# A change to a kernel

A Trainium2 kernel in Tile for eight cores. Each change is traced through the code before it is run; then its result is given, and at the end why.

## The inputs

From the reference program:

~~~python
kernel_name = 'mk_seq_preln_d1_jaxref_r4_bb7288'
~~~

The reference program's inputs, by name, type and shape, before any split over the cores:

~~~text
L0_attn_x: bfloat16 [4, 1024, 256]
L0_attn_W_theta: bfloat16 [64, 256]
L0_attn_W_phi: bfloat16 [64, 256]
L0_attn_W_g: bfloat16 [256, 256]
L0_ffn_ln1_w: bfloat16 [256]
L0_ffn_ln2_w: bfloat16 [256]
L0_ffn_wqkv: bfloat16 [384, 256]
L0_ffn_wo: bfloat16 [256, 256]
L0_ffn_gate_w: bfloat16 [8, 256]
L0_ffn_w13: bfloat16 [8, 1024, 256]
L0_ffn_w2: bfloat16 [8, 256, 512]
~~~

## The kernel

This version passes the check below.

~~~python
from collections import deque
import ml_dtypes
import numpy as np
import concourse.bass as bass
from concourse import mybir
bf = mybir.dt.bfloat16
f16 = mybir.dt.float16
f32 = mybir.dt.float32
f32r = mybir.dt.float32r
u32 = mybir.dt.uint32
A = mybir.AluOpType
ACT = mybir.ActivationFunctionType
X = mybir.AxisListType.X
NEG = -1.0e30
NPBF = ml_dtypes.bfloat16
def input_shard_spec():
    return {"L0_attn_x": (("core_a", "core_b"), None, None)}
def _tables():
    inv = 1.0 / 10000.0 ** (np.arange(0, 16, 2, dtype=np.float32) / np.float32(16))
    fr = np.arange(1024, dtype=np.float32)[:, None] * inv[None, :].astype(np.float32)
    cos, sin = np.cos(fr), np.sin(fr)
    rope = np.concatenate([cos, cos, -sin, sin], -1).astype(np.float32)
    t = {}
    t["rope"] = rope.astype(np.float16)
    t["ident"] = np.eye(128, dtype=NPBF)
    identb = np.zeros((128, 4, 128), NPBF)
    maskb = np.zeros((128, 4, 128), NPBF)
    tri = np.where(np.arange(128)[None, :] > np.arange(128)[:, None], NEG, 0.0)
    for j in range(4):
        for b in range(4):
            for r in range(32):
                identb[32 * j + r, b, 32 * b + r] = 1
                maskb[32 * j + r, b, :] = tri[32 * b + r]
    t["identb"] = identb
    t["maskb"] = maskb
    t["mcol"] = np.stack([np.full((128, 1), -60000.0), np.zeros((128, 1))]).astype(np.float16)
    oh = np.zeros((8, 8, 128), np.float16)
    for e in range(8):
        oh[e, e, :] = 1
    t["oh"] = oh
    t["iota8"] = np.broadcast_to(np.arange(8, dtype=np.float32), (128, 8)).copy()
    return t
def kernel(tc, ins, outs):
    nc = tc.nc
    V, S, P, T, SP = nc.vector, nc.scalar, nc.gpsimd, nc.tensor, nc.sync
    ET = mybir.EngineType
    x = ins["L0_attn_x"]
    out = outs[0]
    tabs = {k: nc.inline_tensor(v, name="tab_" + k) for k, v in _tables().items()}
    pid = SP.partition_id()
    par = SP.snap(pid & 1)
    npar = SP.snap(1 - par)
    with tc.sbuf_pool(name="c", bufs=1) as c, tc.sbuf_pool(name="w", bufs=2) as wk, tc.psum_pool(
        name="sps", bufs=3
    ) as psps, tc.psum_pool(name="acc", bufs=3) as pacc, tc.psum_pool(name="ppv", bufs=1) as ppv, tc.psum_pool(
        name="ppy", bufs=1
    ) as ppy, tc.manual_schedule(engines={ET.PE, ET.Activation, ET.DVE}):
        def sps():
            return psps.tile([128, 512], f32, name="sps")
        def acc():
            return pacc.tile([128, 512], f32, name="acc")
        def acch(dt):
            return pacc.tile([128, 1024], dt, name="acc")
        def spsh(dt):
            return psps.tile([128, 1024], dt, name="sps")
        S.preload_act_table_set("natural_log_exp_and_others")
        eps = c.tile([128, 2], f32, name="eps")
        V.memset(eps[:, 0:1], 1e-5)
        V.memset(eps[:, 1:2], 1e-10)
        xt = c.tile([128, 8, 256], bf, name="xt")
        xv = x[0].rearrange("(i s p) f -> p s i f", s=2, p=128)
        SP.dma_start(out=xt[:, 0:4, :], in_=xv[:, bass.ds(par, 1), :, :])
        SP.dma_start(out=xt[:, 4:8, :], in_=xv[:, bass.ds(npar, 1), :, :])
        ident = c.tile([128, 128], bf, name="ident")
        S.dma_start(out=ident[:], in_=tabs["ident"][:])
        wt = c.tile([64, 256], bf, name="wt")
        wp = c.tile([64, 256], bf, name="wp")
        S.dma_start(out=wt[:], in_=ins["L0_attn_W_theta"][:, :])
        S.dma_start(out=wp[:], in_=ins["L0_attn_W_phi"][:, :])
        wgT = c.tile([128, 2, 256], bf, name="wgT")
        wqT0 = c.tile([128, 2, 384], bf, name="wqT0")
        for k in range(2):
            SP.dma_start_transpose(out=wgT[:, k, :], in_=ins["L0_attn_W_g"][:, k * 128 : k * 128 + 128])
        for k in range(2):
            SP.dma_start_transpose(out=wqT0[:, k, :], in_=ins["L0_ffn_wqkv"][:, k * 128 : k * 128 + 128])
        rope = c.tile([128, 8, 32], f16, name="rope")
        rv = tabs["rope"][:].rearrange("(i s p) f -> p s i f", s=2, p=128)
        SP.dma_start(out=rope[:, 0:4, :], in_=rv[:, bass.ds(par, 1), :, :])
        SP.dma_start(out=rope[:, 4:8, :], in_=rv[:, bass.ds(npar, 1), :, :])
        mcol = c.tile([128, 1], f16, name="mcol")
        SP.dma_start(out=mcol[:], in_=tabs["mcol"][:][bass.ds(par, 1), :, :].rearrange("a p o -> p (a o)"))
        lnw = c.tile([128, 2, 2], bf, name="lnw")
        with nc.allow_non_contiguous_dma(reason="tiny"):
            S.dma_start(out=lnw[:, 0, :], in_=ins["L0_ffn_ln1_w"][:].rearrange("(k p) -> p k", p=128))
            S.dma_start(out=lnw[:, 1, :], in_=ins["L0_ffn_ln2_w"][:].rearrange("(k p) -> p k", p=128))
        gate = c.tile([8, 256], bf, name="gate")
        S.dma_start(out=gate[:], in_=ins["L0_ffn_gate_w"][:, :])
        loaded = {}
        for k, shp, dt in (("identb", [128, 4, 128], bf), ("maskb", [128, 4, 128], bf),
                           ("oh", [8, 8, 128], f16), ("iota8", [128, 8], f32)):
            loaded[k] = c.tile(shp, dt, name=k)
            P.dma_start(out=loaded[k][:], in_=tabs[k][:])
        identb, maskb, oh, iota8 = (loaded[k] for k in ("identb", "maskb", "oh", "iota8"))
        woT = c.tile([128, 2, 256], bf, name="woT")
        w13T = c.tile([128, 8, 2, 1024], bf, name="w13T")
        w2T = c.tile([128, 4, 8, 256], bf, name="w2T")
        w2v = ins["L0_ffn_w2"].rearrange("e h f -> (e h) f")
        for k in range(2):
            SP.dma_start_transpose(out=woT[:, k, :], in_=ins["L0_ffn_wo"][:, k * 128 : k * 128 + 128])
        for e in range(8):
            for k in range(2):
                SP.dma_start_transpose(out=w13T[:, e, k, :], in_=ins["L0_ffn_w13"][e, :, k * 128 : k * 128 + 128])
        for ft in range(4):
            SP.dma_start_transpose(out=w2T[:, ft, :, :].rearrange("p e h -> p (e h)"), in_=w2v[:, ft * 128 : ft * 128 + 128])
        ident16 = c.tile([128, 128], f16, name="ident16")
        P.tensor_copy(ident16[:], ident[:])
        lnf = c.tile([128, 2, 2], f32, name="lnf")
        P.tensor_copy(lnf[:], lnw[:])
        Kp = c.tile([128, 12, 4, 32], f16, name="Kp")
        P.memset(Kp[:], 0.0)
        P.memset(Kp[:, :, :, 16:17], 1.0)
        Va = c.tile([128, 8, 4, 32], f16, name="Va")
        P.memset(Va[:], 0.0)
        P.memset(Va[:, :, :, 16:17], 1.0)
        Qp = c.tile([128, 4, 4, 4, 32], f16, name="Qp")
        P.memset(Qp[:], 0.0)
        P.memset(Qp[:, :, :, :, 17:18], 60.0)
        identf = c.tile([128, 128], f32, name="identf")
        P.tensor_copy(identf[:], ident[:])
        onesf = c.tile([4, 128], f32, name="onesf")
        P.memset(onesf[:], 1.0)
        mhalf = c.tile([128, 1], f32, name="mhalf")
        P.memset(mhalf[:], -0.5)
        st6 = c.tile([128, 8, 6], f32, name="st6")
        mv = c.tile([128, 8, 2], f32, name="mv")
        rstd = c.tile([128, 8], f32, name="rstd")
        xn = c.tile([128, 8, 256], f16, name="xn")
        AT = c.tile([128, 2, 256], f16, name="AT")
        pas = []
        for k in range(2):
            pa = acc()
            T.matmul(pa[:, 0:256], lhsT=wp[:, k * 128 : k * 128 + 128], rhs=wt[:], start=True, stop=True)
            pas.append(pa)
        for h in range(2):
            for t in range(4 * h, 4 * h + 4):
                V.bn_stats(st6[:, t, :], xt[:, t, :])
            for t in range(4 * h, 4 * h + 4):
                V.bn_aggr(mv[:, t, :], st6[:, t, :])
            hs = slice(4 * h, 4 * h + 4)
            S.activation(rstd[:, hs], mv[:, hs, 1], ACT.Ln, bias=eps[:, 0:1])
            S.activation(rstd[:, hs], rstd[:, hs], ACT.Exp, scale=-0.5)
            if h == 0:
                for k in range(2):
                    S.activation(AT[:, k, :], pas[k][:, 0:256], ACT.Copy, scale=64.0)
        for t in range(8):
            (P if t in (3, 7) else V).tensor_scalar(out=xn[:, t, :], in0=xt[:, t, :], scalar1=mv[:, t, 0:1], scalar2=rstd[:, t : t + 1],
                                                    op0=A.subtract, op1=A.mult)
        G16 = c.tile([128, 2, 256], f16, name="G16")
        pG = [sps(), sps()]
        xnT = c.tile([128, 2, 1024], f16, name="xnT")
        pxn = [acch(f16), acch(f16)]
        gorder = (0, 1, 2, 4, 5, 3, 6, 7)
        for n, t in enumerate(gorder):
            for k in range(2):
                T.matmul(pG[k][:, 0:256], lhsT=xn[:, t, k * 128 : k * 128 + 128], rhs=xn[:, t, :], start=n == 0, stop=n == 7)
        S.activation(G16[:, 0, :], pG[0][:, 0:256], ACT.Copy, scale=1.0 / 1024)
        V.tensor_scalar(out=G16[:, 1, :], in0=pG[1][:, 0:256], scalar1=1.0 / 1024, scalar2=None, op0=A.mult)
        for k in range(2):
            for t in range(4):
                T.transpose(pxn[k][:, t * 128 : t * 128 + 128], xn[:, t, k * 128 : k * 128 + 128], ident16[:])
        H16 = c.tile([128, 2, 256], f16, name="H16")
        phs = [sps(), sps()]
        for m in range(2):
            for k in range(2):
                T.matmul(phs[m][:, 0:256], lhsT=G16[:, k, m * 128 : m * 128 + 128], rhs=wgT[:, k, :], start=k == 0, stop=k == 1)
        for k in range(2):
            for t in range(4, 8):
                T.transpose(pxn[k][:, t * 128 : t * 128 + 128], xn[:, t, k * 128 : k * 128 + 128], ident16[:])
        S.copy(H16[:, 0, :], phs[0][:, 0:256])
        V.tensor_copy(H16[:, 1, :], phs[1][:, 0:256])
        M16 = c.tile([128, 2, 256], f16, name="M16")
        pms = [sps(), sps()]
        for m in range(2):
            for k in range(2):
                T.matmul(pms[m][:, 0:256], lhsT=AT[:, k, m * 128 : m * 128 + 128], rhs=H16[:, k, :], start=k == 0, stop=k == 1)
        V.tensor_copy(xnT[:, 0, :], pxn[0][:])
        S.copy(M16[:, 0, :], pms[0][:, 0:256])
        S.copy(M16[:, 1, :], pms[1][:, 0:256])
        V.tensor_copy(xnT[:, 1, :], pxn[1][:])
        x1o = c.tile([128, 4, 256], f32, name="x1o")
        yo = c.tile([128, 4, 256], f32, name="yo")
        st2 = c.tile([128, 8, 6], f32, name="st2")
        mv2 = c.tile([128, 8, 2], f32, name="mv2")
        sy = c.tile([128, 4], f32, name="sy")
        sh = c.tile([128, 8], f32, name="sh")
        nms = c.tile([128, 8], f32, name="nms")
        hq = c.tile([128, 8, 256], f16, name="hq")
        pxs = []
        for hf in range(4):
            px = (sps, acc, sps, acc)[hf]()
            pxs.append(px)
            for u in range(2):
                t = hf * 2 + u
                reg = px[:, u * 256 : u * 256 + 256]
                T.matmul(reg, lhsT=ident[:], rhs=xt[:, t, :], start=u == 0, stop=False, skip_group_check=True)
                for k in range(2):
                    T.matmul(reg, lhsT=xnT[:, k, t * 128 : t * 128 + 128], rhs=M16[:, k, :], start=False, stop=k == 1 and u == 1, skip_group_check=True)
        regs = [pxs[t // 2][:, (t % 2) * 256 : (t % 2) * 256 + 256] for t in range(8)]
        wqT = c.tile([128, 2, 384], f16, name="wqT")
        for h in range(2):
            for t in range(4 * h, 4 * h + 4):
                V.bn_stats(st2[:, t, :], regs[t])
            for t in range(4 * h, 4 * h + 4):
                V.bn_aggr(mv2[:, t, :], st2[:, t, :])
            hs = slice(4 * h, 4 * h + 4)
            S.activation(sh[:, hs], mv2[:, hs, 1], ACT.Ln, bias=eps[:, 1:2], scale=1.0 + 1e-5)
            S.activation(sh[:, hs], sh[:, hs], ACT.Exp, scale=-0.5)
            V.scalar_tensor_tensor(out=nms[:, hs], in0=mv2[:, hs, 0], scalar=-1.0, in1=sh[:, hs], op0=A.mult, op1=A.mult)
            for t in range(4 * h, 4 * h + 4):
                if t % 2:
                    V.tensor_scalar(out=hq[:, t, :], in0=regs[t], scalar1=mv2[:, t, 0:1], scalar2=sh[:, t : t + 1], op0=A.subtract, op1=A.mult)
                else:
                    S.activation(hq[:, t, :], regs[t], ACT.Identity, scale=sh[:, t : t + 1], bias=nms[:, t : t + 1])
            if h == 0:
                S.activation(sy[:], mv2[:, 0:4, 1], ACT.Ln, bias=eps[:, 0:1])
                S.activation(sy[:], sy[:], ACT.Exp, scale=-0.5)
                for t in range(0, 4, 2):
                    S.copy(x1o[:, t : t + 2, :].rearrange("p t f -> p (t f)"), pxs[t // 2][:])
        S.preload_act_table_set("exp_and_others")
        for t in range(4):
            P.tensor_scalar(out=yo[:, t, :], in0=x1o[:, t, :], scalar1=mv2[:, t, 0:1], scalar2=sy[:, t : t + 1], op0=A.subtract, op1=A.mult)
        for k in range(2):
            V.tensor_scalar(out=wqT[:, k, :], in0=wqT0[:, k, :], scalar1=lnf[:, 0, k : k + 1], scalar2=None, op0=A.mult)
        hT = c.tile([128, 2, 1024], f16, name="hT")
        for h in range(2):
            for k in range(2):
                pt = (spsh if h else acch)(f16)
                for t in range(4):
                    T.transpose(pt[:, t * 128 : t * 128 + 128], hq[:, 4 * h + t, k * 128 : k * 128 + 128], ident16[:])
                (S.copy if k else V.tensor_copy)(hT[:, k, h * 512 : h * 512 + 512], pt[:, 0:512])
        def qkv(t0):
            own = t0 < 4
            n = 384 if own else 128
            nh = (n - 64) // 16
            qk = wk.tile([128, 2, 20, 16], f16, name="qk")
            for u in range(2):
                t = t0 + u
                pq = (acc if u else sps)()
                for k in range(2):
                    T.matmul(pq[:, 0:n], lhsT=hT[:, k, t * 128 : t * 128 + 128], rhs=wqT[:, k, 384 - n : 384], start=k == 0, stop=k == 1)
                S.copy(qk[:, u, 0:nh, :], pq[:, 0 : n - 64].rearrange("p (h d) -> p h d", d=16))
                S.copy(Va[:, t, :, 0:16], pq[:, n - 64 : n].rearrange("p (j d) -> p j d", j=4))
            t1 = wk.tile([128, 2, 20, 16], f16, name="t1")
            t2 = wk.tile([128, 2, 20, 16], f16, name="t2")
            cosb = rope[:, t0 : t0 + 2, 0:16].unsqueeze(2).to_broadcast([128, 2, nh, 16])
            V.tensor_tensor(out=t1[:, :, 0:nh, :], in0=qk[:, :, 0:nh, :], in1=cosb, op=A.mult)
            for hf in range(2):
                sb_ = rope[:, t0 : t0 + 2, 16 + 8 * hf : 24 + 8 * hf].unsqueeze(2).to_broadcast([128, 2, nh, 8])
                V.tensor_tensor(out=t2[:, :, 0:nh, 8 * hf : 8 * hf + 8], in0=qk[:, :, 0:nh, 8 - 8 * hf : 16 - 8 * hf], in1=sb_, op=A.mult)
            if own:
                for u in range(2):
                    V.tensor_tensor(out=Qp[:, t0 + u, :, :, 0:16].rearrange("p g j d -> p j g d"),
                                    in0=t1[:, u, 0:16, :].rearrange("p (j g) d -> p j g d", j=4),
                                    in1=t2[:, u, 0:16, :].rearrange("p (j g) d -> p j g d", j=4), op=A.add)
            V.tensor_tensor(out=Kp[:, t0 : t0 + 2, :, 0:16], in0=t1[:, :, nh - 4 : nh, :], in1=t2[:, :, nh - 4 : nh, :], op=A.add)
            if not own:
                V.tensor_copy(Kp[:, t0 + 4 : t0 + 6, :, 0:17], Kp[:, t0 : t0 + 2, :, 0:17])
                V.tensor_copy(Kp[:, t0 + 4 : t0 + 6, :, 17:18], mcol[:].unsqueeze(1).unsqueeze(1).to_broadcast([128, 2, 4, 1]))
        KT = c.tile([128, 12, 128], f16, name="KT")
        QT0 = c.tile([128, 4, 4, 128], f16, name="QT0")
        QT = c.tile([128, 4, 4, 128], f16, name="QT")
        def k_transpose(a, eng):
            pt = acch(f16)
            for t in range(4):
                T.transpose(pt[:, t * 128 : t * 128 + 128], Kp[:, a * 4 + t, :, :].rearrange("p j d -> p (j d)"), ident16[:])
            eng(KT[:, a * 4 : a * 4 + 4, :].rearrange("p t k -> p (t k)"), pt[:, 0:512])
        def q_transpose(dst, i, eng):
            pt = acch(f16)
            for g in range(4):
                T.transpose(pt[:, g * 128 : g * 128 + 128], Qp[:, i, g, :, :].rearrange("p j d -> p (j d)"), ident16[:])
            eng(dst[:, i, :, :].rearrange("p g q -> p (g q)"), pt[:, 0:512])
        qkv(0)
        qkv(2)
        qkv(4)
        qkv(6)
        k_transpose(0, S.copy)
        q_transpose(QT0, 0, S.copy)
        q_transpose(QT0, 1, S.copy)
        k_transpose(2, S.copy)
        q_transpose(QT0, 2, S.copy)
        q_transpose(QT0, 3, S.copy)
        k_transpose(1, S.copy)
        ksq = wk.tile([128, 8, 4, 16], f32, name="ksq", bufs=1)
        P.tensor_tensor(out=ksq[:], in0=Kp[:, 0:8, :, 0:16], in1=Kp[:, 0:8, :, 0:16], op=A.mult)
        qsq = wk.tile([128, 3, 16, 16], f32, name="qsq", bufs=1)
        P.tensor_tensor(out=qsq[:], in0=Qp[:, 1:4, :, :, 0:16].rearrange("p i g j d -> p i (g j) d"),
                        in1=Qp[:, 1:4, :, :, 0:16].rearrange("p i g j d -> p i (g j) d"), op=A.mult)
        rows = lambda j: slice(32 * j, 32 * j + 32)
        mx = c.tile([128, 4, 4, 4], f32, name="mx")
        for gp in range(2):
            for j in range(4):
                pm = sps()
                for u in range(2):
                    o = u * 256
                    lq = QT0[rows(j), 0, gp * 2 + u, :]
                    kw = dict(tile_position=(32 * j, 0), skip_group_check=True)
                    T.matmul(pm[:, o : o + 128], lhsT=lq, rhs=KT[rows(j), 0, :], start=u == 0, stop=False, **kw)
                    for b in range(4):
                        T.matmul(pm[:, o : o + 128], lhsT=identb[rows(j), b, :], rhs=maskb[rows(j), b, :], start=False, stop=False, **kw)
                    T.matmul(pm[:, o + 128 : o + 256], lhsT=lq, rhs=KT[rows(j), 8, :], start=False, stop=u == 1, **kw)
                V.tensor_reduce(out=mx[:, 0, gp * 2 : gp * 2 + 2, j], in_=pm[:].rearrange("p (u k) -> p u k", u=2), axis=X, op=A.max)
        y2 = c.tile([128, 4, 256], f32, name="y2")
        h2 = c.tile([128, 4, 256], f16, name="h2")
        h2T = c.tile([128, 4, 2, 128], f16, name="h2T")
        ss = c.tile([128, 4], f32, name="ss")
        h2e = c.tile([128, 4, 8, 2, 128], f16, name="h2e")
        res = c.tile([128, 4, 256], bf, name="res")
        every = c.tile([128, 4, 8, 256], bf, name="every")
        pvs = {}
        posts = deque()
        moes = deque()
        def set_max(i):
            V.tensor_scalar(out=Qp[:, i, :, :, 16], in0=mx[:, i, :, :], scalar1=-1.0, scalar2=None, op0=A.mult)
            q_transpose(QT, i, V.tensor_copy)
        pend = deque()
        def pv(item):
            i, n, kt, j, pt, last = item
            T.matmul(pvs[i][rows(j), :], lhsT=Va[:, kt - 4 if kt >= 8 else kt, j, :], rhs=pt[:],
                     start=n == 0, stop=last, tile_position=(0, 32 * j), skip_group_check=True)
        def flush(keep):
            while len(pend) > keep:
                i, items = pend.popleft()
                for it in items:
                    pv(it)
                if items[0][5] and items[0][3] == 2:
                    posts.append((i, post(i)))
        def attn(i):
            pvs[i] = ppv.tile([128, 512], f32, name="pv")
            kts = [i] + list(range(i)) + list(range(4, 4 + i)) + [8 + i]
            for n, kt in enumerate(kts):
                for jp in range(2):
                    items = []
                    for j in (2 * jp, 2 * jp + 1):
                        pst = sps()
                        T.matmul(pst[:], lhsT=KT[rows(j), kt, :], rhs=QT[rows(j), i, :, :].rearrange("p g q -> p (g q)"),
                                 start=True, stop=True, tile_position=(32 * j, 0))
                        items.append((pst, j))
                    its = []
                    for pst, j in items:
                        pt = wk.tile([128, 512], bf, name="pt", bufs=10)
                        S.activation(pt[:], pst[:], ACT.Exp, scale=0.25)
                        if kt == i:
                            P.affine_select(out=pt[:].rearrange("p (g q) -> p g q", g=4), in_=pt[:].rearrange("p (g q) -> p g q", g=4),
                                            pattern=[[0, 4], [1, 128]], compare_op=A.is_ge, fill=0.0, base=0, channel_multiplier=-1)
                        its.append((i, n, kt, j, pt, n == len(kts) - 1))
                    flush(2)
                    pend.append((i, its))
                    yield
        def post(i):
            po = pvs[i]
            os_ = wk.tile([128, 512], f32, name="os")
            S.copy(os_[:], po[:])
            yield
            pT = acc()
            for g in range(4):
                T.transpose(pT[:, g * 128 : g * 128 + 128], os_[:, g * 128 : g * 128 + 128], identf[:])
            pTv = pT[:].rearrange("p (g j d) -> p g j d", g=4, j=4)
            rc = wk.tile([128, 4, 4, 1], f32, name="rc")
            V.reciprocal(rc[:], pTv[:, :, :, 16:17])
            on = wk.tile([128, 16, 16], f16, name="on")
            V.tensor_tensor(out=on[:].rearrange("p (j g) d -> p g j d", g=4), in0=pTv[:, :, :, 0:16], in1=rc[:].to_broadcast([128, 4, 4, 16]), op=A.mult)
            yield
            po2 = acch(f16)
            onf = on[:].rearrange("p h d -> p (h d)")
            for k in range(2):
                T.transpose(po2[:, k * 128 : k * 128 + 128], onf[:, k * 128 : k * 128 + 128], ident16[:])
            oT = wk.tile([128, 256], f16, name="oT")
            V.tensor_copy(oT[:], po2[:, 0:256])
            yield
            pw = acc()
            for k in range(2):
                T.matmul(pw[:, 0:256], lhsT=oT[:, k * 128 : k * 128 + 128], rhs=woT[:, k, :], start=k == 0, stop=k == 1)
            V.tensor_tensor(out=y2[:, i, :], in0=pw[:, 0:256], in1=yo[:, i, :], op=A.add)
            junk = wk.tile([128, 256], bf, name="junk")
            S.activation(junk[:], y2[:, i, :], ACT.Square, accum_out=ss[:, i : i + 1])
            P.tensor_tensor(out=x1o[:, i, :], in0=x1o[:, i, :], in1=y2[:, i, :], op=A.add)
            yield
            P.tensor_scalar(out=ss[:, i : i + 1], in0=ss[:, i : i + 1], scalar1=1.0 / 256, scalar2=1e-5, op0=A.mult, op1=A.add)
            P.tensor_tensor(out=ss[:, i : i + 1], in0=ss[:, i : i + 1], in1=mhalf[:], op=A.pow)
            V.tensor_scalar(out=h2[:, i, :], in0=y2[:, i, :], scalar1=ss[:, i : i + 1], scalar2=None, op0=A.mult)
            yield
            pt = acch(f16)
            for k in range(2):
                T.transpose(pt[:, k * 128 : k * 128 + 128], h2[:, i, k * 128 : k * 128 + 128], ident16[:])
            for k in range(2):
                V.tensor_scalar(out=h2T[:, i, k, :], in0=pt[:, k * 128 : k * 128 + 128], scalar1=lnf[:, 1, k : k + 1], scalar2=None, op0=A.mult)
            yield
            plg = acc()
            for k in range(2):
                T.matmul(plg[:, 0:8], lhsT=h2T[:, i, k, :], rhs=gT[:, k, :], start=k == 0, stop=k == 1)
            v8 = wk.tile([128, 8], f32, name="v8")
            i8 = wk.tile([128, 8], u32, name="i8")
            V.max(out=v8[:], in_=plg[:, 0:8])
            ww = wk.tile([128, 4], f32, name="ww")
            S.activation(ww[:, 0:1], v8[:, 0:1], ACT.Exp, scale=-1.0, bias=v8[:, 1:2])
            V.max_index(i8[:], v8[:], plg[:, 0:8])
            i8f = wk.tile([128, 2], f32, name="i8f")
            V.tensor_copy(i8f[:], i8[:, 0:2])
            yield
            V.tensor_scalar(out=ww[:, 1:2], in0=ww[:, 0:1], scalar1=2.0, scalar2=2.0, op0=A.mult, op1=A.add)
            V.reciprocal(ww[:, 2:3], ww[:, 1:2])
            V.tensor_tensor(out=ww[:, 3:4], in0=ww[:, 0:1], in1=ww[:, 2:3], op=A.mult)
            w1 = wk.tile([128, 8], f32, name="w1")
            wf = wk.tile([128, 8], f32, name="wf")
            wfh = wk.tile([128, 8], f16, name="wfh")
            V.tensor_scalar(out=w1[:], in0=iota8[:], scalar1=i8f[:, 0:1], scalar2=ww[:, 2:3], op0=A.is_equal, op1=A.mult)
            V.tensor_scalar(out=wf[:], in0=iota8[:], scalar1=i8f[:, 1:2], scalar2=ww[:, 3:4], op0=A.is_equal, op1=A.mult)
            V.tensor_tensor(out=wfh[:], in0=w1[:], in1=wf[:], op=A.add)
            yield
            pt = acch(f16)
            T.transpose(pt[0:8, 0:128], wfh[:], ident16[:])
            wfT = wk.tile([8, 128], f16, name="wfT")
            V.tensor_copy(wfT[:], pt[0:8, 0:128])
            yield
            for eh in range(2):
                pb = acc()
                for e in range(4):
                    T.matmul(pb[:, e * 128 : e * 128 + 128], lhsT=oh[:, eh * 4 + e, :], rhs=wfT[:], start=True, stop=True, skip_group_check=True)
                wb = wk.tile([128, 4, 128], f16, name="wb")
                S.copy(wb[:].rearrange("p e t -> p (e t)"), pb[:])
                V.tensor_tensor(out=h2e[:, i, eh * 4 : eh * 4 + 4, :, :], in0=h2T[:, i, :, :].unsqueeze(1).to_broadcast([128, 4, 2, 128]),
                                in1=wb[:].unsqueeze(2).to_broadcast([128, 4, 2, 128]), op=A.mult)
                yield
            moes.append(moe(i))
        def moe(i):
            py = ppy.tile([128, 512], f32, name="y")
            def half(e, hf):
                pp = acc()
                for ft in range(4):
                    for k in range(2):
                        T.matmul(pp[:, ft * 128 : ft * 128 + 128],
                                 lhsT=w13T[:, e, k, hf * 512 + ft * 128 : hf * 512 + ft * 128 + 128],
                                 rhs=(h2T[:, i, k, :] if hf == 0 else h2e[:, i, e, k, :]), start=k == 0, stop=k == 1)
                return pp
            def yy(e, gt):
                for ft in range(4):
                    T.matmul(py[:, 0:256], lhsT=gt[:, ft * 128 : ft * 128 + 128], rhs=w2T[:, ft, e, :],
                             start=e == 0 and ft == 0, stop=e == 7 and ft == 3)
            prev = None
            for e in range(8):
                pa = half(e, 0)
                th = wk.tile([128, 512], bf, name="th")
                S.activation(th[:], pa[:], ACT.Tanh, scale=0.5)
                yield
                pb = half(e, 1)
                uu = wk.tile([128, 512], bf, name="uu")
                V.scalar_tensor_tensor(out=uu[:], in0=th[:], scalar=1.0, in1=pa[:], op0=A.add, op1=A.mult)
                yield
                if prev is not None:
                    yy(e - 1, prev)
                gt = wk.tile([128, 512], bf, name="gt", bufs=3)
                V.tensor_tensor(out=gt[:], in0=pb[:], in1=uu[:], op=A.mult)
                prev = gt
                yield
            yy(7, prev)
            V.tensor_tensor(out=res[:, i, :], in0=py[:, 0:256], in1=x1o[:, i, :], op=A.add)
            send(i)
            yield
        def step(queue):
            if not queue:
                return False
            gen = queue[0][1] if isinstance(queue[0], tuple) else queue[0]
            try:
                next(gen)
            except StopIteration:
                queue.popleft()
            return True
        set_max(0)
        a0 = attn(0)
        next(a0)
        sub = c.tile([128, 3, 4, 4], f32, name="sub")
        for jp in range(4):
            for lo, hi in ((1, 3), (3, 4)):
                pm = acc()
                for i in range(lo, hi):
                    for g in range(4):
                        o = (i - lo) * 256 + g * 64
                        T.matmul(pm[:, o : o + 64], lhsT=QT0[rows(jp), i, g, :], rhs=KT[rows(jp), 0, 0:64], start=o == 0, stop=i == hi - 1 and g == 3,
                                 tile_position=(32 * jp, 0), skip_group_check=True)
                V.tensor_reduce(out=sub[:, lo - 1 : hi - 1, :, jp], in_=pm[:, 0 : (hi - lo) * 256].rearrange("p (i g k) -> p i g k", g=4, k=64), axis=X, op=A.max)
            if jp < 3:
                next(a0)
        gT = c.tile([128, 2, 8], bf, name="gT")
        pg = acch(bf)
        for k in range(2):
            T.transpose(pg[:, k * 8 : k * 8 + 8], gate[:, k * 128 : k * 128 + 128], ident[0:8, 0:8])
        S.copy(gT[:].rearrange("p k e -> p (k e)"), pg[:, 0:16])
        k2 = c.tile([128, 8, 4], f32, name="k2")
        V.tensor_reduce(out=k2[:], in_=ksq[:], axis=X, op=A.add)
        k2m = c.tile([128, 4], f32, name="k2m")
        V.tensor_reduce(out=k2m[:], in_=k2[:].rearrange("p t j -> p j t"), axis=X, op=A.max)
        bnd = c.tile([128, 3, 4, 4], f32, name="bnd")
        V.tensor_reduce(out=bnd[:].rearrange("p i g j -> p i (g j)"), in_=qsq[:], axis=X, op=A.add)
        pk = acc()
        T.transpose(pk[0:4, 0:128], k2m[:], identf[:])
        k2c = c.tile([4, 1], f32, name="k2c")
        V.tensor_reduce(out=k2c[:], in_=pk[0:4, 0:128], axis=X, op=A.max)
        k2d = c.tile([4, 4], f32, name="k2d")
        V.tensor_scalar(out=k2d[:], in0=identf[0:4, 0:4], scalar1=k2c[:], scalar2=None, op0=A.mult)
        pk2 = acc()
        T.matmul(pk2[:, 0:4], lhsT=onesf[0:4, :], rhs=k2d[:], start=True, stop=True)
        V.tensor_tensor(out=bnd[:].rearrange("p i g j -> p (i g) j"), in0=bnd[:].rearrange("p i g j -> p (i g) j"),
                        in1=pk2[:, 0:4].unsqueeze(1).to_broadcast([128, 12, 4]), op=A.add)
        V.tensor_scalar(out=mx[:, 1:4, :, :], in0=bnd[:], scalar1=0.5, scalar2=-304.0, op0=A.mult, op1=A.add)
        gap = c.tile([128, 3, 4, 4], f32, name="gap")
        V.tensor_tensor(out=gap[:], in0=mx[:, 1:4, :, :], in1=sub[:], op=A.subtract)
        gmx = c.tile([128, 1], f32, name="gmx")
        V.tensor_reduce(out=gmx[:], in_=gap[:].rearrange("p i g j -> p (i g j)"), axis=X, op=A.max)
        pk3 = acc()
        T.transpose(pk3[0:1, 0:128], gmx[:], identf[:])
        gm1 = c.tile([1, 1], f32, name="gm1")
        V.tensor_reduce(out=gm1[:], in_=pk3[0:1, 0:128], axis=X, op=A.max)
        flag = c.tile([1, 1], mybir.dt.int32, name="flag")
        V.tensor_scalar(out=flag[:], in0=gm1[:], scalar1=296.0, scalar2=None, op0=A.is_gt)
        V.tensor_tensor(out=mx[:, 1:4, :, :], in0=mx[:, 1:4, :, :], in1=sub[:], op=A.max)
        for _ in a0:
            pass
        flush(0)
        fl = nc.values_load(flag[0:1, 0:1])
        with tc.If(fl > 0):
            for i in range(1, 4):
                for g in range(4):
                    for j in range(4):
                        kw = dict(tile_position=(32 * j, 0), skip_group_check=True)
                        n = i * 128
                        lq = QT0[rows(j), i, g, :]
                        m2 = wk.tile([128, 2], f32, name="m2")
                        for s, kd in ((0, i), (1, 8 + i)):
                            pm = sps()
                            T.matmul(pm[:, 0:n], lhsT=lq, rhs=KT[rows(j), 4 * s : 4 * s + i, :].rearrange("p t k -> p (t k)"), start=True, stop=False, **kw)
                            T.matmul(pm[:, n : n + 128], lhsT=lq, rhs=KT[rows(j), kd, :], start=False, stop=s == 1, **kw)
                            if s == 0:
                                for b in range(4):
                                    T.matmul(pm[:, n : n + 128], lhsT=identb[rows(j), b, :], rhs=maskb[rows(j), b, :], start=False, stop=b == 3, **kw)
                            V.tensor_reduce(out=m2[:, s : s + 1], in_=pm[:, 0 : n + 128], axis=X, op=A.max)
                        V.tensor_tensor(out=mx[:, i, g, j : j + 1], in0=m2[:, 0:1], in1=m2[:, 1:2], op=A.max)
        evs = [every[:, i, :, :] for i in range(4)]
        with tc.collective(replica_groups=[list(range(8))], shared_outs=evs, sems=4) as cc:
            def send(i):
                cc.remote_dma_broadcast_einops(evs[i], res[:, i, :], remote_sem=cc.sems[i], repeat="R p f -> S p R f")
            def store(i):
                cc.wait_inc(cc.sems[i], 16, acquire=[evs[i]])
                for r in range(0, 8, 4):
                    ov = out[r // 2 : r // 2 + 2].rearrange("b (i s p) f -> p i b s f", s=2, p=128)
                    for b in range(2):
                        SP.dma_start(out=ov[:, i, b, :, :], in_=every[:, i, r + 2 * b : r + 2 * b + 2, :])
            set_max(1)
            for i in range(1, 4):
                for n, _ in enumerate(attn(i)):
                    if n == 2 and i < 3:
                        set_max(i + 1)
                    step(posts)
                    step(posts)
                    step(moes)
                    step(moes)
            flush(0)
            while posts or moes:
                step(moes)
                step(posts)
            for i in range(4):
                store(i)
~~~

## The check

Each version is built for the chip and then run in the instruction-level simulator with its race detector on. The run must end, and the outputs must be finite and agree with the reference within bounds. A version can fail by a data race, a semaphore race, a deadlock, NaN or inf, wrong values, a read of memory that it has not written, or a refusal by the build. The simulator fills memory that was never written with NaN and refuses most reads of bytes that still belong to an earlier tile. Tile gives a tile its slot at its first write; tiles of one tag take their slots in the order in which the code first writes them, while other ready work may be reordered; a deadlock over slots is found when the kernel is built.

## Change 1, to the kernel above

~~~diff
--- before.py
+++ after.py
@@ -23,16 +23,9 @@
     t = {}
     t["rope"] = rope.astype(np.float16)
     t["ident"] = np.eye(128, dtype=NPBF)
-    identb = np.zeros((128, 4, 128), NPBF)
-    maskb = np.zeros((128, 4, 128), NPBF)
     tri = np.where(np.arange(128)[None, :] > np.arange(128)[:, None], NEG, 0.0)
-    for j in range(4):
-        for b in range(4):
-            for r in range(32):
-                identb[32 * j + r, b, 32 * b + r] = 1
-                maskb[32 * j + r, b, :] = tri[32 * b + r]
-    t["identb"] = identb
-    t["maskb"] = maskb
+    z = np.zeros((128, 128))
+    t["maskb"] = np.stack([tri, z, tri, z], 1).astype(NPBF)
     t["mcol"] = np.stack([np.full((128, 1), -60000.0), np.zeros((128, 1))]).astype(np.float16)
     oh = np.zeros((8, 8, 128), np.float16)
     for e in range(8):
@@ -51,8 +44,8 @@
     par = SP.snap(pid & 1)
     npar = SP.snap(1 - par)
     with tc.sbuf_pool(name="c", bufs=1) as c, tc.sbuf_pool(name="w", bufs=2) as wk, tc.psum_pool(
-        name="sps", bufs=3
-    ) as psps, tc.psum_pool(name="acc", bufs=3) as pacc, tc.psum_pool(name="ppv", bufs=1) as ppv, tc.psum_pool(
+        name="sps", bufs=2
+    ) as psps, tc.psum_pool(name="acc", bufs=4) as pacc, tc.psum_pool(name="ppv", bufs=1) as ppv, tc.psum_pool(
         name="ppy", bufs=1
     ) as ppy, tc.manual_schedule(engines={ET.PE, ET.Activation, ET.DVE}):
         def sps():
@@ -67,6 +60,21 @@
         eps = c.tile([128, 2], f32, name="eps")
         V.memset(eps[:, 0:1], 1e-5)
         V.memset(eps[:, 1:2], 1e-10)
+        Kp = c.tile([128, 12, 4, 32], f16, name="Kp")
+        V.memset(Kp[:], 0.0)
+        V.memset(Kp[:, :, :, 16:17], 1.0)
+        Va = c.tile([128, 8, 4, 32], f16, name="Va")
+        V.memset(Va[:], 0.0)
+        V.memset(Va[:, :, :, 16:17], 1.0)
+        Qp = c.tile([128, 4, 4, 4, 32], f16, name="Qp")
+        V.memset(Qp[:], 0.0)
+        V.memset(Qp[:, :, :, :, 17:18], 60.0)
+        warm = c.tile([128, 512], bf, name="warm")
+        V.memset(warm[:], 0.0)
+        def heat(n, cols=512):
+            pw_ = ppy.tile([128, 512], f32, name="y")
+            for _ in range(n):
+                T.matmul(pw_[:, 0:cols], lhsT=warm[:, 0:128], rhs=warm[:, 0:cols], start=True, stop=True)
         xt = c.tile([128, 8, 256], bf, name="xt")
         xv = x[0].rearrange("(i s p) f -> p s i f", s=2, p=128)
         SP.dma_start(out=xt[:, 0:4, :], in_=xv[:, bass.ds(par, 1), :, :])
@@ -96,11 +104,10 @@
         gate = c.tile([8, 256], bf, name="gate")
         S.dma_start(out=gate[:], in_=ins["L0_ffn_gate_w"][:, :])
         loaded = {}
-        for k, shp, dt in (("identb", [128, 4, 128], bf), ("maskb", [128, 4, 128], bf),
-                           ("oh", [8, 8, 128], f16), ("iota8", [128, 8], f32)):
+        for k, shp, dt in (("maskb", [128, 4, 128], bf), ("oh", [8, 8, 128], f16), ("iota8", [128, 8], f32)):
             loaded[k] = c.tile(shp, dt, name=k)
             P.dma_start(out=loaded[k][:], in_=tabs[k][:])
-        identb, maskb, oh, iota8 = (loaded[k] for k in ("identb", "maskb", "oh", "iota8"))
+        maskb, oh, iota8 = (loaded[k] for k in ("maskb", "oh", "iota8"))
         woT = c.tile([128, 2, 256], bf, name="woT")
         w13T = c.tile([128, 8, 2, 1024], bf, name="w13T")
         w2T = c.tile([128, 4, 8, 256], bf, name="w2T")
@@ -116,15 +123,6 @@
         P.tensor_copy(ident16[:], ident[:])
         lnf = c.tile([128, 2, 2], f32, name="lnf")
         P.tensor_copy(lnf[:], lnw[:])
-        Kp = c.tile([128, 12, 4, 32], f16, name="Kp")
-        P.memset(Kp[:], 0.0)
-        P.memset(Kp[:, :, :, 16:17], 1.0)
-        Va = c.tile([128, 8, 4, 32], f16, name="Va")
-        P.memset(Va[:], 0.0)
-        P.memset(Va[:, :, :, 16:17], 1.0)
-        Qp = c.tile([128, 4, 4, 4, 32], f16, name="Qp")
-        P.memset(Qp[:], 0.0)
-        P.memset(Qp[:, :, :, :, 17:18], 60.0)
         identf = c.tile([128, 128], f32, name="identf")
         P.tensor_copy(identf[:], ident[:])
         onesf = c.tile([4, 128], f32, name="onesf")
@@ -137,6 +135,7 @@
         xn = c.tile([128, 8, 256], f16, name="xn")
         AT = c.tile([128, 2, 256], f16, name="AT")
         pas = []
+        heat(14)
         for k in range(2):
             pa = acc()
             T.matmul(pa[:, 0:256], lhsT=wp[:, k * 128 : k * 128 + 128], rhs=wt[:], start=True, stop=True)
@@ -297,18 +296,6 @@
                         in1=Qp[:, 1:4, :, :, 0:16].rearrange("p i g j d -> p i (g j) d"), op=A.mult)
         rows = lambda j: slice(32 * j, 32 * j + 32)
         mx = c.tile([128, 4, 4, 4], f32, name="mx")
-        for gp in range(2):
-            for j in range(4):
-                pm = sps()
-                for u in range(2):
-                    o = u * 256
-                    lq = QT0[rows(j), 0, gp * 2 + u, :]
-                    kw = dict(tile_position=(32 * j, 0), skip_group_check=True)
-                    T.matmul(pm[:, o : o + 128], lhsT=lq, rhs=KT[rows(j), 0, :], start=u == 0, stop=False, **kw)
-                    for b in range(4):
-                        T.matmul(pm[:, o : o + 128], lhsT=identb[rows(j), b, :], rhs=maskb[rows(j), b, :], start=False, stop=False, **kw)
-                    T.matmul(pm[:, o + 128 : o + 256], lhsT=lq, rhs=KT[rows(j), 8, :], start=False, stop=u == 1, **kw)
-                V.tensor_reduce(out=mx[:, 0, gp * 2 : gp * 2 + 2, j], in_=pm[:].rearrange("p (u k) -> p u k", u=2), axis=X, op=A.max)
         y2 = c.tile([128, 4, 256], f32, name="y2")
         h2 = c.tile([128, 4, 256], f16, name="h2")
         h2T = c.tile([128, 4, 2, 128], f16, name="h2T")
@@ -333,7 +320,9 @@
                 for it in items:
                     pv(it)
                 if items[0][5] and items[0][3] == 2:
-                    posts.append((i, post(i)))
+                    pg = post(i)
+                    next(pg)
+                    posts.append(pg)
         def attn(i):
             pvs[i] = ppv.tile([128, 512], f32, name="pv")
             kts = [i] + list(range(i)) + list(range(4, 4 + i)) + [8 + i]
@@ -469,15 +458,22 @@
         def step(queue):
             if not queue:
                 return False
-            gen = queue[0][1] if isinstance(queue[0], tuple) else queue[0]
             try:
-                next(gen)
+                next(queue[0])
             except StopIteration:
                 queue.popleft()
             return True
-        set_max(0)
-        a0 = attn(0)
-        next(a0)
+        def exact0():
+            for gp in range(2):
+                for j in range(4):
+                    pm = acc()
+                    kw = dict(skip_group_check=True)
+                    T.matmul(pm[:], lhsT=ident[:], rhs=maskb[:], start=True, stop=False, **kw)
+                    for u in range(2):
+                        T.matmul(pm[:, u * 256 : u * 256 + 256].rearrange("p (t k) -> p t k", t=2), lhsT=QT0[rows(j), 0, gp * 2 + u, :], rhs=KT[rows(j), 0:9:8, :],
+                                 start=False, stop=u == 1, tile_position=(32 * j, 0), **kw)
+                    V.tensor_reduce(out=mx[:, 0, gp * 2 : gp * 2 + 2, j], in_=pm[:].rearrange("p (u k) -> p u k", u=2), axis=X, op=A.max)
+                    yield
         sub = c.tile([128, 3, 4, 4], f32, name="sub")
         for jp in range(4):
             for lo, hi in ((1, 3), (3, 4)):
@@ -488,8 +484,6 @@
                         T.matmul(pm[:, o : o + 64], lhsT=QT0[rows(jp), i, g, :], rhs=KT[rows(jp), 0, 0:64], start=o == 0, stop=i == hi - 1 and g == 3,
                                  tile_position=(32 * jp, 0), skip_group_check=True)
                 V.tensor_reduce(out=sub[:, lo - 1 : hi - 1, :, jp], in_=pm[:, 0 : (hi - lo) * 256].rearrange("p (i g k) -> p i g k", g=4, k=64), axis=X, op=A.max)
-            if jp < 3:
-                next(a0)
         gT = c.tile([128, 2, 8], bf, name="gT")
         pg = acch(bf)
         for k in range(2):
@@ -523,25 +517,22 @@
         flag = c.tile([1, 1], mybir.dt.int32, name="flag")
         V.tensor_scalar(out=flag[:], in0=gm1[:], scalar1=296.0, scalar2=None, op0=A.is_gt)
         V.tensor_tensor(out=mx[:, 1:4, :, :], in0=mx[:, 1:4, :, :], in1=sub[:], op=A.max)
-        for _ in a0:
-            pass
-        flush(0)
         fl = nc.values_load(flag[0:1, 0:1])
-        with tc.If(fl > 0):
+        with tc.If(fl > 0, preferred_fallthrough_block=False):
             for i in range(1, 4):
+                n = i * 128
                 for g in range(4):
                     for j in range(4):
-                        kw = dict(tile_position=(32 * j, 0), skip_group_check=True)
-                        n = i * 128
+                        kw = dict(skip_group_check=True)
+                        kq = dict(tile_position=(32 * j, 0), skip_group_check=True)
                         lq = QT0[rows(j), i, g, :]
                         m2 = wk.tile([128, 2], f32, name="m2")
                         for s, kd in ((0, i), (1, 8 + i)):
-                            pm = sps()
-                            T.matmul(pm[:, 0:n], lhsT=lq, rhs=KT[rows(j), 4 * s : 4 * s + i, :].rearrange("p t k -> p (t k)"), start=True, stop=False, **kw)
-                            T.matmul(pm[:, n : n + 128], lhsT=lq, rhs=KT[rows(j), kd, :], start=False, stop=s == 1, **kw)
+                            pm = acc()
                             if s == 0:
-                                for b in range(4):
-                                    T.matmul(pm[:, n : n + 128], lhsT=identb[rows(j), b, :], rhs=maskb[rows(j), b, :], start=False, stop=b == 3, **kw)
+                                T.matmul(pm[:, n : n + 128], lhsT=ident[:], rhs=maskb[:, 0, :], start=True, stop=False, **kw)
+                            T.matmul(pm[:, 0:n], lhsT=lq, rhs=KT[rows(j), 4 * s : 4 * s + i, :].rearrange("p t k -> p (t k)"), start=s == 1, stop=False, **kq)
+                            T.matmul(pm[:, n : n + 128], lhsT=lq, rhs=KT[rows(j), kd, :], start=False, stop=True, **kq)
                             V.tensor_reduce(out=m2[:, s : s + 1], in_=pm[:, 0 : n + 128], axis=X, op=A.max)
                         V.tensor_tensor(out=mx[:, i, g, j : j + 1], in0=m2[:, 0:1], in1=m2[:, 1:2], op=A.max)
         evs = [every[:, i, :, :] for i in range(4)]
@@ -555,10 +546,19 @@
                     for b in range(2):
                         SP.dma_start(out=ov[:, i, b, :, :], in_=every[:, i, r + 2 * b : r + 2 * b + 2, :])
             set_max(1)
-            for i in range(1, 4):
+            ex = deque([exact0()])
+            order = (1, 0, 2, 3)
+            for bi, i in enumerate(order):
                 for n, _ in enumerate(attn(i)):
-                    if n == 2 and i < 3:
-                        set_max(i + 1)
+                    if i == 1:
+                        step(ex)
+                        step(ex)
+                        if n == 4:
+                            set_max(0)
+                        if n == 6:
+                            set_max(2)
+                    if i == 2 and n == 2:
+                        set_max(3)
                     step(posts)
                     step(posts)
                     step(moes)
@@ -567,5 +567,5 @@
             while posts or moes:
                 step(moes)
                 step(posts)
-            for i in range(4):
+            for i in order:
                 store(i)
~~~

### Trace

1. The diff in order.
- `_tables`: `identb` and the banded `maskb` go; `maskb` becomes `np.stack([tri, z, tri, z], 1)`, shape [128,4,128].
- PSUM pools: `sps` 3 to 2, `acc` 3 to 4.
- `Kp`, `Va` and `Qp` allocation and memsets move from Pool to DVE and earlier; `warm` is added, and `heat` writes a tile of tag `y` in `ppy`.
- Loads: `identb` drops out.
- `heat(14)` runs before the `pas` matmuls.
- The eager block for `mx[:, 0]` is removed; the generator `exact0` replaces it, with `acc` tiles.
- `flush` runs the first step of `post` at once; `step` loses its tuple case.
- The early `a0` attention is removed; `tc.If` gains a keyword, and its body uses `acc` and a full-array mask matmul.
- Attention and store order becomes (1, 0, 2, 3), with new `set_max` positions.

2. Mask values. `lhsT=ident[:], rhs=maskb[:]` gives pm[q, b·128+k] = maskb[q, b, k], which is NEG where k > q for b = 0 and 2, and zero for b = 1 and 3. The scores for u land at u·256, with t = 0 from KT tile 0 and t = 1 from KT tile 8 through `KT[rows(j), 0:9:8, :]`, indices 0 and 8. So tri falls on columns 0-127 and 256-383, zero on the others. The old block put the mask on `pm[:, o : o + 128]` with o = 0, 256: the same columns. KT 8 is filled by `k_transpose(2, S.copy)` and KT 0 by `k_transpose(0, S.copy)`, both earlier.

3. Written bits in `exact0`. The mask matmul has start=True and covers 512 fp32 columns, one whole 2 KiB bank and four quadrants, so every bit is cleared and then set. Both score matmuls have start=False and accumulate where the bit is set. Only the u = 1 matmul stops. The reduce over `pm[:]` reads 512 written columns.

4. Written bits in the If body. For s = 0 the mask matmul starts on columns n..n+127; with i = 3, n = 384 and the end is 512, inside the bank. Its clear covers the whole bank, as the Trainium skill's PSUM page states for the first matmul of a group. Columns 0..n-1 then have clear bits, so the start=False write overwrites; columns n.. accumulate on tri. For s = 1 the first write starts and clears, and the second overwrites. `pm[:, 0 : n + 128]` is fully written either way.

5. Do the mask matmul and the score matmul collide in one bank? The first uses all 128 rows, the second only row strip 32j, both on PE. The PSUM page warns of different row tiles reaching one bank at once. In one `pm` only one j appears, and the full-array matmul occupies strip j too, so the two are not disjoint row tiles. MATMULs start and complete in program order by the tensor-engine page. No second strip writes the bank before its DVE reduce, and the slot's next user waits for that reduce. The mixed full/strip pair is not named by the Trainium skill as a collision, but it does not clear that pair by name either; a small doubt remains.

6. Shapes. `T.matmul(pm[:], ..., rhs=maskb[:])` has an output of [128,512] and a moving operand of [128,4,128]: the element counts agree at 512, the ranks do not. The score matmul next to it reshapes its output to `p t k`. An operand is a start address with step and count pairs, so the hardware form is legal; whether the builder compares shapes or sizes is not in the printed lines. Likewise `preferred_fallthrough_block=False` is a builder keyword whose definition is left out.

7. Two `sps` slots: is there a place that needs three? `pG`, `phs` and `pms` each hold two; each pair is read by ACT or DVE before the next pair's first write in program order (`G16` before `phs`, `H16` before `pms`). `pxs` takes `sps` for hf 0 and 2, `acc` for hf 1 and 3. The `hT` transposes take `spsh` only for h = 1, after all `hq` and `x1o` reads are issued. In attention each trip writes two `pst` and issues both Exp reads before the next trip. Two suffice.

8. Four `acc` slots. `pas` and `pxn` hold two each. Across yields only `moe` holds one, `pa` or `pb`; `pT`, `po2`, `pw`, `plg`, `pb` of `post`, and `pm` of `exact0` are read before their yield. No write waits on a later reader. Banks total 2 + 4 + 1 + 1 = 8.

9. `heat`: `V.memset(warm[:], 0.0)` fills all 512 columns first. Its 14 matmuls write bank `y` and nothing reads them. `moe` later takes the slot with its own start=True, on the same engine.

10. Does the single `pv` bank deadlock or lose data in the new order? attn(1) has kts [1,0,4,9], eight trips. After its last trip `pend` holds three entries. attn(0) trips 0, 1 and 2 pop one each; at trip 2 the last of block 1 is popped and `next(pg)` issues `S.copy(os_[:], po[:])`. The first pv of block 0 is issued in trip 3, after that copy. With four trips, attn(0) again leaves three, and attn(2) repeats this. The final `flush(0)` handles block 3. The copy is before every overwriting write, so the slot wait has an earlier reader.

11. When are `mx` and `QT` ready? `set_max(1)` precedes attn(1), and `mx[:, 1:4]` is written before the If. `exact0` has eight yields; trips n = 0..3 take two each, giving (gp, j) = (0,0) and (0,1) first, (0,2) and (0,3) next, (1,2) and (1,3) last. At n = 4 the first `step(ex)` ends it, the second finds it empty, and `set_max(0)` then reads a complete `mx[:, 0]`. n = 6 exists for `set_max(2)`; attn(2) has twelve trips, so n = 2 runs `set_max(3)` before attn(3).

12. `os` has two slots. `post(1)` starts at attn(0) trip 2 and gets two steps a trip from there; it is past its transposes within that trip. Posts 0, 2 and 3 follow with at least ten steps between. `posts` now holds bare generators, matching `next(queue[0])`; the local `pg` in `flush` does not touch the PSUM `pg`.

13. Moved memsets: `Kp`, `Va` and `Qp` are filled by DVE before `qkv` writes columns 0:16, with cross-engine waits by Tile; `warm` takes 1 KiB per partition and `identb` frees 1 KiB. No `identb` reader remains.

14. Collective: each block keeps its own `cc.sems[i]`, increment 16 and `evs[i]`; stores wait in the send order 1, 0, 2, 3 on every core. No semaphore is shared between blocks.

15. Weighing: no certain fault was found. The riskiest new access is the full-array mask matmul followed by strip matmuls in one bank, with a single strip per `pm`; next is the rank difference of `maskb[:]` against `pm[:]`, which would be a build refusal. A pass is the forecast.

Verdict before the run: it passes the check (chance of passing: 72 in 100).

### Result

The version passed the check.

## Why change 1 passed

A near version deadlocked:

~~~text
concourse.bass_interp.DeadlockException: Deadlock detected!
Tile pv_1391 (needed by I-1481, InstMatmult from kernel.py::315) is waiting for a slot of tag 'pv' (without tag= or offset=, a tile's tag is its name) of pool 'ppv' (bufs=1); all of that tag's slots are held by pv_1323.
If the tiles on a line above must be live at the same time, raise bufs= for their tag or give some of them another tag.
Core 0, ins I-1482, InstMatmult from kernel.py::315 deadlocked waiting for instruction I-1481, InstMatmult from kernel.py::315 to start in instruction I-1482
[cut]
~~~

From that version to this one:

~~~diff
--- before.py
+++ after.py
@@ -321,5 +321,7 @@
                     pv(it)
                 if items[0][5] and items[0][3] == 2:
-                    posts.append((i, post(i)))
+                    pg = post(i)
+                    next(pg)
+                    posts.append(pg)
         def attn(i):
             pvs[i] = ppv.tile([128, 512], f32, name="pv")
@@ -457,7 +459,6 @@
             if not queue:
                 return False
-            gen = queue[0][1] if isinstance(queue[0], tuple) else queue[0]
             try:
-                next(gen)
+                next(queue[0])
             except StopIteration:
                 queue.popleft()
~~~

The tightest place is the single `pv` slot (`bufs=1`). Block 2's first pv matmul writes a new `pv` tile, so block 0's last reader, `S.copy(os_[:], po[:])`, must finish before it. The settled Tile rule decides, with PE and ACT held to the written order by `tc.manual_schedule`: a slot is given at the first write, and the holder must be released first.

`post` takes twelve `next` calls to finish. In order (1, 0, 2, 3), `flush` makes `post(1)` at attn(0) trip 2. Through attn(0) trips 2 and 3 and attn(2) trips 0 and 1 it gets eight steps. At attn(2) trip 2 `post(0)` is made behind it.

In the near version, `posts.append((i, post(i)))` runs nothing. Both steps of trip 2 go to `post(1)`, which reaches ten of twelve. Trip 3's `flush(2)` then issues block 2's first pv matmul ahead of `post(0)`'s copy. The message agrees: pv_1391, needed by I-1481, waits for the slot held by pv_1323. These are likely blocks 2 and 0; the message does not name the blocks. I-1482 waits for I-1481.

Here `next(pg)` issues the copy inside `flush`, whatever stands in the queue. In the earlier kernel the order 0, 1, 2, 3 protected the append: `post(0)` finished during attn(1)'s eight trips, sixteen steps, before `post(1)` was queued.

The trace in hindsight. Step 10 decided it: it placed the copy from `next(pg)` before each overwriting pv write. It did not say that without that call `post(0)` would have queued behind `post(1)`.

Step 12 is false: "at least ten steps between". From `post(1)` to `post(0)` there are four trips, eight queue steps, so `post(1)` has done nine of twelve calls when `post(0)` starts. The `os` conclusion stands, since `post(1)` read its `os_` by its second call.

The pass settles step 6's builder doubts about `maskb[:]` ranks and `preferred_fallthrough_block`, which rested on left-out lines. For step 5's full-array and strip writes in one bank it settles only the simulator, not the chip.

To carry over. When work blocks are reordered around a single-slot PSUM tile under `tc.manual_schedule`, count the generator steps and check that the tile's last reader is issued before the next tile's first write, even when an older generator is still at the head of the queue.
